# A change to a kernel

A Trainium2 kernel in raw Bass. Each change is traced through the code before it is run; then its result is given, and at the end why.

## The inputs

From the reference program:

~~~python
kernel_name = 'mk_conv_seq_d2_conv_nhwc768_r4_d220d0'
~~~

The reference program's inputs, by name, type and shape:

~~~text
x: float32 [4, 16, 16, 192]
L0_conv_ln1_g: float32 [192]
L0_conv_ln1_b: float32 [192]
L0_conv_qkv_w: float32 [192, 576]
L0_conv_qkv_b: float32 [576]
L0_conv_proj_w: float32 [192, 192]
L0_conv_proj_b: float32 [192]
L0_conv_rel_pos_h: float32 [27, 16]
L0_conv_rel_pos_w: float32 [27, 16]
L0_conv_ln2_g: float32 [192]
L0_conv_ln2_b: float32 [192]
L0_conv_fc1_w: float32 [192, 768]
L0_conv_fc1_b: float32 [768]
L0_conv_fc2_w: float32 [768, 192]
L0_conv_fc2_b: float32 [192]
L1_conv_w1: float32 [2, 8, 24, 24]
L1_conv_b1: float32 [2, 8, 24]
L1_conv_w2: float32 [2, 8, 24, 24]
L1_conv_b2: float32 [2, 8, 24]
~~~

## The kernel

This version passes the check below. Parts that the changes do not touch are left out, as marked.

~~~python
from contextlib import ExitStack
import concourse.bass as bass
from concourse import mybir
import numpy as np
F32 = mybir.dt.float32
F32R = mybir.dt.float32r
ALU = mybir.AluOpType
ACT = mybir.ActivationFunctionType
AX = mybir.AxisListType
B, H, W, C = 4, 16, 16, 192
NH, HD, WS = 12, 16, 14
MLP = 768
EPS = 1e-6
CF = C // 2
NT = B * H * W // 128
HH = NH // 2
WIN = WS * WS
HWIN = WIN // 2
GC = B * WIN
QB, QR, QN = GC, GC + 128, GC + 256
PADB = (WS - 2) * WS
PADR = WS * (WS - 2) + (WS - 2) * 2
KB, KPB = GC, GC + 112
KR = KPB + PADB
KPR = KR + 128
KN = KPR + PADR
BIG = 1e30
NB = 8
BS = C // NB
SHRINK = 0.01
NW = 9
CAS = C + 1
# ... lines 33 to 37 left out
    def key(col, kh, kw):
        for part in range(2):
            k[64 + 4 * kh + part, col] = HD ** 0.5
            k[66 + 4 * kw + part, col] = HD ** 0.5
# ... lines 42 to 114 left out
def bank_order():
    count, place = [0] * 8, {}
    def add(key, bank):
        place[key] = (bank, count[bank])
        count[bank] += 1
    turn = [0]
    def rotate(keys):
        for key in keys:
            add(key, turn[0] % 8)
            turn[0] += 1
# ... lines 125 to 133 left out
        for u in range(6):
            add(("S", h, u), (0, 1, 7)[(6 * h + u) % 3])
            add(("E", h, u), (2, 3, 5)[(6 * h + u) % 3])
        add(("pvg", h), 4)
    for n in range(1, NH + 3):
        if n <= NH:
            add(("mx", n - 1), 6)
        if n >= 4 and n % 2 == 0:
            add(("pvw", n // 2 - 2), 6)
    add("f1c", 7)
    for n in range(2):
        for u in range(2):
            add(("eT", u, n), u)
    add(("wT", 0), 0)
    turn[0] = 1
    rotate([("wT", 1), ("eT", 0, 2), ("eT", 1, 2)])
    rotate([("oT", f, bp) for bp in (2, 0, 1) for f in range(2)])
    rotate([("pr", n) for n in range(4)])
    rotate(["w2T", "b2w", "w2p"])
    rotate([("mT", 0, f) for f in range(2)])
    rotate([("f1", 0, m) for m in range(5)])
    rotate([("mT", 1, f) for f in range(2)])
    rotate([("f1", 0, 5)] + [("f1", 1, m) for m in range(6)])
    rotate([("f2", n) for n in range(4)])
    rotate([("fa", n, f) for n in range(4) for f in (1, 0)])
    rotate([("fb", n) for n in range(4)])
    rotate([("fc", f, p) for f in range(2) for p in range(2)])
    rotate([("m1", f, p) for p in range(3) for f in range(2)])
# ... lines 162 to 166 left out
def build(nc, a):
    place = bank_order()
    ctx = ExitStack()
    with ctx:
        def sb(name, shape, dt=F32):
            return ctx.enter_context(nc.sbuf_tensor(name, shape, dt))
        def sem(name):
            return ctx.enter_context(nc.semaphore(name))
        bank = [ctx.enter_context(nc.psum_tensor(f"bank{i}", [128, 512], F32)) for i in range(8)]
        bank_full = [sem(f"bank_full{i}") for i in range(8)]
        bank_free = [sem(f"bank_free{i}") for i in range(8)]
        def ps(key):
            return bank[place[key][0]]
        def filled(key):
            return bank_full[place[key][0]]
        def emptied(key):
            return bank_free[place[key][0]]
        def is_full(key):
            return bank_full[place[key][0]], place[key][1] + 1
        def is_read(key):
            return bank_free[place[key][0]], place[key][1] + 1
        def is_free(key):
            return bank_free[place[key][0]], place[key][1]
        first = sb("first", [128, 128 + 4 + 6])
# ... lines 191 to 194 left out
        ln2 = sb("ln2", [CF, 2, 2])
# ... lines 196 to 198 left out
        f1b = sb("f1b", [128, 6])
        gelu_warm = sb("gelu_warm", [128, 1])
        f1s = sb("f1s", [128, 6])
# ... lines 202 to 209 left out
        with ExitStack() as early:
            wqkv = early.enter_context(nc.sbuf_tensor("wqkv", [CF, 2, 3 * C], F32))
            early.enter_context(nc.sbuf_tensor("beside_wqkv", [CF, 2 * MLP - 6 * C], F32))
            wf1_raw = early.enter_context(nc.sbuf_tensor("wf1_raw", [CF, 2, MLP], F32))
        wf1 = sb("wf1", [CF, 2, 2, MLP], F32R)
        wf2 = sb("wf2", [128, 6, C])
        half4 = sb("half4", [CF, NB // 2])
        w12 = sb("w12", [CF, 2, 2, 2, BS])
        b1c = sb("b1c", [CF, 2, 2])
        b20c = sb("b20c", [CF, 2])
        b2r = sb("b2r", [128, 2, C])
        NOP, NOK, OWN = 6, 6, 5
        Q_STEPS = [(0, 0), (0, 1), (0, 2)]
        K_STEPS = [(0, 3), (0, 4), (0, 5)]
        R_STEPS = [(1, 2), (1, 3), (1, 4), (1, 5)]
        W_STEPS = [(8, 3), (9, 3), (10, 3), (11, 3)]
        B_STEPS = [(NH, 3), (NH + 1, 1), (NH + 1, 3), (NH + 2, 0), (NH + 2, 3)]
        E_LAG = 15
        negmax = sb("negmax", [128, 2, 16])
        negmax2 = sb("negmax2", [128, 2, 2, 2, 8])
        maxt = sb("maxt", [32, 2, 128], F32R)
        def raw(t):
            return t.bitcast(F32)
        ARENA = 32512
        QF_AT = 8 * QN + 4 * QN + 4 * KN + 2 * WS * 84
        with ExitStack() as last:
            last.enter_context(nc.sbuf_tensor("ahead_of_last", [128, QF_AT], F32))
            q_last = last.enter_context(nc.sbuf_tensor("q_last", [128, QN], F32R))
            k_last = last.enter_context(nc.sbuf_tensor("k_last", [128, KN], F32R))
        arena = sb("arena", [128, ARENA])
        with ExitStack() as scores:
            qop = scores.enter_context(nc.sbuf_tensor("qop", [128, OWN, QN], F32R))
            kop = scores.enter_context(nc.sbuf_tensor("kop", [128, OWN, KN], F32R))
        with ExitStack() as mlp:
            h2t = mlp.enter_context(nc.sbuf_tensor("h2t", [CF, 2, 2, 1024], F32R))
        later = sb("later", [128, OWN * QN + OWN * KN])
        def layout(*items, at=0):
            views = []
            for rows, dims, dt in items:
                n = int(np.prod(dims))
                v = arena[0:rows, at:at + n]
                if dt is not F32:
                    v = v.bitcast(dt)
                names = "abcdefg"[:len(dims)]
                if len(dims) > 1:
                    v = v.rearrange(f"p ({' '.join(names)}) -> p {' '.join(names)}",
                                    **{names[i]: dims[i] for i in range(len(dims))})
                views.append(v)
                at += n
            assert at <= ARENA, at
            return views
# ... lines 261 to 279 left out
        def qo(h):
            return qop[:, h % NOP] if h % NOP < OWN else q_last[:, :]
        def ko(h):
            return kop[:, h % NOK] if h % NOK < OWN else k_last[:, :]
        xn_at = vaug_at + 11 * NH * 32
        xn = arena[:, xn_at:xn_at + NT * C].rearrange("p (t c) -> p t c", t=NT)
        qw = arena[0:CF, xn_at:xn_at + 1024]
        rows_at = xn_at + NT * C
        rows_k = arena[64:128, rows_at:rows_at + KN]
        rows_q = arena[96:128, 0:QN]
        x1_at = 2 * MLP + 2 * 1024
        gl_at = x1_at + 3 * NT * C
        on, onw, rden, rdenw = layout(
            (HWIN, (2, B, C), F32),
            (128, (2, C), F32),
            (HWIN, (2, NH, B), F32),
            (128, (NH, 2), F32), at=gl_at + 6 * 1024)
        ot, x1, x1b, x1n, gl = layout(
            (CF, (2, 1024), F32),
            (128, (NT, C), F32),
# ... lines 300 to 315 left out
        def over(at, rows, a, b):
            return later[0:rows, at:at + a * b].rearrange("p (a b) -> p a b", a=a)
# ... lines 318 to 334 left out
        small_in = sem("small_in")
        weights_in = sem("weights_in")
        relw_in = [sem(f"relw_in{i}") for i in range(2)]
        wqkv_in = sem("wqkv_in")
        bv_in = sem("bv_in")
        rows_in = sem("rows_in")
        late_in = sem("late_in")
        wf1_in = sem("wf1_in")
        wf1_high = sem("wf1_high")
        wf1_scaled = sem("wf1_scaled")
        wf1_split = sem("wf1_split")
        h2_high = sem("h2_high")
        tables_in = sem("tables_in")
        qrows_set = sem("qrows_set")
        qrows_copied = sem("qrows_copied")
        krows_set = [sem(f"krows_set{i}") for i in range(NOK)]
        set_up = sem("set_up")
        zeros_set = sem("zeros_set")
        ones_set = sem("ones_set")
# ... lines 354 to 399 left out
        GROUPS = [(0, 2 * WIN), (2 * WIN, 4 * WIN), (GC, QN)]
        def win(t, piece, b0, nb):
            if piece == "G":
                return t[:, b0 * WIN:(b0 + nb) * WIN].rearrange("p (b h w) -> p b h w", b=nb, h=WS)
            if piece == "B":
                return t[:, QB + b0 * 28:QB + (b0 + nb) * 28].rearrange("p (b h w) -> p b h w", b=nb, h=2)
            return t[:, QR + b0 * 32:QR + (b0 + nb) * 32].rearrange("p (b h w) -> p b h w", b=nb, h=H)
        def nat(t, piece, nb):
            v = t.rearrange("p (b h w) -> p b h w", b=nb, h=H)
            return {"G": v[:, :, 0:WS, 0:WS], "B": v[:, :, WS:H, 0:WS], "R": v[:, :, :, WS:W]}[piece]
# ... lines 410 to 426 left out
        def q_rows(h, part):
            f, j = h // HH, h % HH
            src = q2[j:j + HH * (HD - 1) + 1:HH, f, part, None, :].to_broadcast([HD, 2, QN])
            return raw(qo(h)[32 * part:32 * part + 32]), raw(src)
# ... lines 431 to 454 left out
            def load_maxima(h):
                sp.wait_ge(*is_read(("mx", h)))
                sp.dma_start(raw(qo(h)[126:128, 0:GC]), raw(maxt[0:16, h % 2, 0:HWIN])).then_inc(maxg_loaded[h % 2], 16)
                sp.dma_start(raw(qo(h)[126:128, QB:QN]), raw(maxt[16:32:4, h % 2])).then_inc(maxw_loaded[h % 2], 16)
# ... lines 459 to 478 left out
        def _(pool):
# ... lines 480 to 486 left out
            def scales(ln, t0, n):
                nc.gpsimd.tensor_tensor(rstd[:, ln, t0:t0 + n], veps[:, ln, t0:t0 + n], mhalf[:, 0:n],
                                        ALU.pow).then_inc(rstd_done, 1)
# ... lines 490 to 494 left out
            def halves(row):
                return row.rearrange("n o -> (n o)").rearrange("(f p) -> p f", p=CF)
# ... lines 497 to 515 left out
            def pad_k(f):
                pool.wait_ge(*is_read(("k", f, 2)))
                for at, n in ((KPB + 16, PADB - 16), (KPR, PADR)):
                    nc.gpsimd.tensor_copy(k2[:, f, :, at:at + n],
                                          k2[:, f, :, KPB:KPB + 1].to_broadcast([CF, 2, n])).then_inc(k_padded, 1)
# ... lines 521 to 539 left out
            for f in range(2):
                for j in range(HH):
# ... lines 542 to 559 left out
                    if h == OWN - 1:
                        for c in range(2):
                            pool.dma_start(wf1_raw[:, c], a["fc1_w"][CF * c:CF * c + CF, :]).then_inc(wf1_in, 16)
                        for dst, src in later_inputs[12:]:
                            pool.dma_start(dst, src, allow_slow_non_contiguous=True).then_inc(late_in, 16)
                    if h + 1 < NH:
                        load_k(h + 1)
                    if h < 2:
                        pool.wait_ge(k_padded, 2)
                        pool.wait_ge(krows_set[2 + h], 1)
                        nc.gpsimd.tensor_copy(kop[64:128, 3 + h], rows_k).then_inc(krows_set[3 + h], 1)
                    if h == OWN - 1:
                        pool.wait_ge(krows_set[4], 1)
                        pad_k(1)
            for i in range(NOP):
                pool.wait_ge(r_loaded[i], 16 * len(range(i, HH, NOP)))
            for h in range(NH - NOK, NH):
                pool.wait_ge(k_loaded[h % NOK], 32 * (h // NOK + 1))
            pool.wait_ge(late_in, 15 * 16)
            for t in range(NT):
                nc.gpsimd.tensor_tensor(xt[:, t], xt[:, t], pb[:], ALU.add).then_inc(xpb_done, 1)
            nc.gpsimd.tensor_tensor(wsum[:, 0], w12[:, 1, 0], w12[:, 1, 1], ALU.add).then_inc(wsum_done, 1)
            nc.gpsimd.tensor_tensor(wsum[:, 1], w12[:, 1, 0], w12[:, 1, 1], ALU.subtract).then_inc(wsum_done, 1)
            pool.wait_ge(wsum_done, 2)
            for i in range(2):
                for x in range(2):
                    nc.gpsimd.tensor_tensor(
                        wbd[:, i, x].rearrange("p f (n o) -> p f n o", n=NB // 2),
                        (w12[:, 0, x] if i == 0 else wsum[:, x])[:, :, None].to_broadcast([CF, 2, NB // 2, BS]),
                        half4[:, None, :, None].to_broadcast([CF, 2, NB // 2, BS]), ALU.mult).then_inc(wbd_done, 1)
            pool.wait_ge(wbd_done, 4)
            nc.gpsimd.tensor_tensor(wps[:], wbd[:, 1, 0], wbd[:, 1, 1], ALU.add).then_inc(wps_done, 1)
            pool.wait_ge(*is_full("f1c"))
            for dst, name in stage_tables:
                pool.dma_start(dst, a[name]).then_inc(tables_in, 16)
            for c in range(2):
                pool.wait_ge(wf1_high, 2 * (c + 1))
                nc.gpsimd.tensor_tensor(wf1_raw[:, c], wf1_raw[:, c], ln2[:, c, 0:1].to_broadcast([CF, MLP]),
                                        ALU.mult).then_inc(wf1_scaled, 1)
            for c in range(2):
                pool.wait_ge(wf1_scaled, c + 1)
                nc.gpsimd.tensor_tensor(wf1[:, 1, c], wf1_raw[:, c], wf1[:, 0, c].bitcast(F32),
                                        ALU.subtract).then_inc(wf1_split, 1)
            nc.gpsimd.tensor_tensor(bsum, b2r[:, 0], b2r[:, 1], ALU.add).then_inc(bsum_done, 1)
            for i in range(2):
                pool.wait_ge(veps_done, 5 + i)
                scales(1, 4 * i, 4)
            for n in range(4):
                pool.wait_ge(*is_read(("pr", n)))
                for t in (2 * n, 2 * n + 1):
                    nc.gpsimd.tensor_tensor(x1b[:, t], x1[:, t], f2b[:], ALU.add).then_inc(x1b_done, 1)
        def grid_read(eng, f, bp, into):
            key = ("hT", bp, f)
            eng.wait_ge(*is_full(key))
            into(win(h1t[:, f], "G", 2 * bp, 2), nat(ps(key)[0:CF, :], "G", 2)).then_inc(h1_grid[f], 1)
        def edges_read(f, bp, into):
            key = ("hT", bp, f)
            into(win(h1t[:, f], "B", 2 * bp, 2), nat(ps(key)[0:CF, :], "B", 2))
            into(win(h1t[:, f], "R", 2 * bp, 2), nat(ps(key)[0:CF, :], "R", 2)).then_inc(emptied(key), 1)
        def outputs_read(eng, copy, f, bp):
            key = ("oT", f, bp)
            eng.wait_ge(*is_full(key))
            if bp < 2:
                ins = copy(nat(ot[:, f, 512 * bp:512 * bp + 512], "G", 2),
                           ps(key)[0:CF, 0:2 * WIN].rearrange("p (b h w) -> p b h w", b=2, h=WS))
            else:
                copy(nat(ot[:, f], "B", B), ps(key)[0:CF, 0:112].rearrange("p (b h w) -> p b h w", b=B, h=2))
                ins = copy(nat(ot[:, f], "R", B),
                           ps(key)[0:CF, 128:256].rearrange("p (b h w) -> p b h w", b=B, h=H))
            ins.then_inc(emptied(key), 1)
        def fa_places(n):
            return (lambda bank: bank[0:CF, 0:400].rearrange("p (t m) -> p t m", t=2)[:, :, 0:128]
                    .rearrange("p t (m h) -> p t m h", m=16),
                    lambda row: row.rearrange("p (m g) -> p m g", m=16)[:, :, 16 * n:16 * n + 16]
                    .rearrange("p m (t h) -> p t m h", t=2))
        def flipped(copy, n, f):
            src = ps(("fa", n, f))[0:CF, 0:400].rearrange("p (t m) -> p t m", t=2)
            dst = an[:, f].rearrange("p (v g) -> p v g", v=NW)[:, :, 16 * n:16 * n + 16]
            return copy(dst.rearrange("p v (t h) -> p t v h", t=2),
                        src[:, :, 128:200].rearrange("p t (v h) -> p t v h", v=NW))
        def ia_places(n):
            if n < 2:
                return (lambda bank: bank[0:CF, 0:448].rearrange("p (t m g) -> p t m g", t=2, m=16),
                        lambda row: row.rearrange("p (m g) -> p m g", m=16)[:, :, 28 * n:28 * n + 28]
                        .rearrange("p m (t g) -> p t m g", t=2))
            return (lambda bank: bank[0:CF, 0:128].rearrange("p (m g) -> p m g", m=16),
                    lambda row: row.rearrange("p (m g) -> p m g", m=16)[:, :, 56:64])
        def by_parity(key):
            return ps(key)[:, 0:2 * C].rearrange("p (j s k) -> p j s k", j=2, s=2)
        def interleaved(t):
            return t[:, :, 0:C].rearrange("p j (k s) -> p j s k", s=2)
        def ib_read(eng, copy, n):
            key = ("ib", n)
            eng.wait_ge(*is_full(key))
            dst = ibq[:, 2 * n:2 * n + 2]
            copy(interleaved(dst), by_parity(key))
            copy(dst[:, :, C:C + 1], by_parity(key)[:, :, 0, 0:1]).then_inc(emptied(key), 1)
        def k_places(key, f, g, part):
            c0, c1 = GROUPS[g]
            src = ps(key)[0:CF, 0:c1 - c0]
            if g < 2:
                return k2[:, f, part, c0:c1], src
            dst = k2[:, f, part, KB:KB + 2 * (KR - KB)].rearrange("p (g c) -> p g c", g=2)[:, :, 0:128]
            return dst, src.rearrange("p (g c) -> p g c", g=2)
# ... lines 664 to 666 left out
            def normalised_odd(i):
                t = 2 * i + 1
                act.wait_ge(nmr_done, i + 1)
                nc.scalar.activation(xn[:, t], xt[:, t], ACT.Identity, scale=rstd[:, 0, t:t + 1],
                                     bias=nmr[:, t:t + 1]).then_inc(xn_odd, 1)
            def scaled(f):
                return lambda dst, src: nc.scalar.activation(dst, src, ACT.Identity, scale=ln1[:, f, 0:1],
                                                             bias=ln1[:, f, 1:2])
# ... lines 675 to 685 left out
            def rel_high(f, axis, p):
                key = ("rel", f, axis, p)
                act.wait_ge(*is_full(key))
                for src, dst in rel_pieces(axis, ps(key)[0:84, :], p, relc[:, f, axis, 0]):
                    ins = nc.scalar.copy(dst, src)
                ins.then_inc(r_high, 1)
# ... lines 692 to 706 left out
            def k_high_part(f, g):
                key = ("k", f, g)
                act.wait_ge(*is_full(key))
                dst, src = k_places(key, f, g, 0)
                nc.scalar.activation(dst, src, ACT.Identity, bias=bqkv[:, 2 + f:3 + f]).then_inc(k_high, 1)
# ... lines 712 to 772 left out
            nc.scalar.copy(w2t.rearrange("p x f c -> p (x f c)"), ps("w2T")[0:CF, 0:4 * CF]).then_inc(emptied("w2T"), 1)
            act.wait_ge(late_in, 15 * 16)
            def h2_high_part(bp):
                for f in range(2):
                    key = ("mT", bp, f)
                    act.wait_ge(*is_full(key))
                    nc.scalar.copy(h2t[:, 0, f, 512 * bp:512 * bp + 512], ps(key)[0:CF, :]).then_inc(h2_high, 1)
# ... lines 780 to 799 left out
            def difference_kept(f, p):
                key, (c0, c1) = ("m1", f, p), ((0, 252), (252, 504), (504, 576))[p]
                act.wait_ge(*is_full(key))
                nc.scalar.copy(od[:, f, c0:c1], ps(key)[0:CF, 256:256 + c1 - c0]).then_inc(od_kept, 1)
            def mixed(f, p):
                c0, c1 = ((0, 252), (252, 504), (504, 576))[p]
                act.wait_ge(*is_read(("m1", f, p)))
                nc.scalar.activation(o1[:, :, f, c0:c1], o1[:, :, f, c0:c1], ACT.Relu).then_inc(o1_done, 1)
# ... lines 808 to 830 left out
        def _(dve):
            def pair_stats(ln, i, src):
                for t in (2 * i, 2 * i + 1):
                    ins = nc.vector.bn_stats(stats[:, ln, t], src[:, t])
                ins.then_inc(stats_done, 1)
            def means_and_variances(ln, t0, n):
                for t in range(t0, t0 + n):
                    ins = nc.vector.bn_aggr(mv[:, ln, t], stats[:, ln, t])
                ins.then_inc(mean_done, 1)
                means[0] += 1
                dve.wait_ge(mean_done, means[0])
                nc.vector.tensor_scalar(veps[:, ln, t0:t0 + n], mv[:, ln, t0:t0 + n, 1], EPS, None,
                                        ALU.add).then_inc(veps_done, 1)
            means = [0]
            nc.vector.memset(vaug[:, :, :, HD:2 * HD], 1.0).then_inc(ones_set, 1)
            def measured(i):
                dve.wait_ge(x_in[i], 16)
                pair_stats(0, i, xt)
                dve.wait_ge(stats_done, i + 1)
                means_and_variances(0, 2 * i, 2)
            def normalised_even(i):
                t = 2 * i
                dve.wait_ge(rstd_done, i + 1)
                nc.vector.scalar_tensor_tensor(nmr[:, t:t + 2], mv[:, 0, t:t + 2, 0], -1.0, rstd[:, 0, t:t + 2],
                                               ALU.mult, ALU.mult).then_inc(nmr_done, 1)
                nc.vector.tensor_scalar(xn[:, t], xt[:, t], mv[:, 0, t, 0:1], rstd[:, 0, t:t + 1], ALU.subtract,
                                        ALU.mult).then_inc(xn_even, 1)
# ... lines 858 to 862 left out
            def scaled(dst, src):
                return nc.vector.tensor_scalar(dst, src, ln1[:, 1, 0:1], ln1[:, 1, 1:2], ALU.mult, ALU.add)
# ... lines 865 to 867 left out
            def rel_low(f, axis, p):
                key = ("rel", f, axis, p)
                dve.wait_ge(r_high, 4 * f + 2 * axis + p + 1)
                part = ps(key)[0:84, :]
                for (src, low), (_, high) in zip(rel_pieces(axis, part, p, relc[:, f, axis, 1]),
                                                 rel_pieces(axis, part, p, relc[:, f, axis, 0])):
                    ins = nc.vector.tensor_tensor(low, src, high.bitcast(F32), ALU.subtract)
                ins.then_inc(emptied(key), 1)
            def q_low(f, g):
                key, (c0, c1) = ("q", f, g), GROUPS[g]
                dve.wait_ge(q_high, 3 * f + g + 1)
                nc.vector.scalar_tensor_tensor(q2[:, f, 1, c0:c1], ps(key)[0:CF, 0:c1 - c0], bqkv[:, f:f + 1],
                                               q2[:, f, 0, c0:c1].bitcast(F32), ALU.add,
                                               ALU.subtract).then_inc(emptied(key), 1)
            def turned(f):
                dve.wait_ge(q_high, 3 * (f + 1))
                nc.vector.tensor_copy(qw.rearrange("p (w b h) -> p b h w", w=W, b=B),
                                      qf[:, f].rearrange("p (b h w) -> p b h w", b=B, h=H)).then_inc(q_turned, 1)
            def k_low(f, g):
                key = ("k", f, g)
                dve.wait_ge(k_high, 3 * f + g + 1)
                dst, src = k_places(key, f, g, 1)
                high, _ = k_places(key, f, g, 0)
                nc.vector.scalar_tensor_tensor(dst, src, bqkv[:, 2 + f:3 + f], high.bitcast(F32), ALU.add,
                                               ALU.subtract).then_inc(emptied(key), 1)
# ... lines 893 to 895 left out
            def values(n):
                key = ("v", n)
                dve.wait_ge(*is_full(key))
                rows, tiles = (HWIN, 2) if n < 4 else ((112, 1), (128, 1))[n - 4]
                t = 2 * n if n < 4 else 4 + n
                nc.vector.tensor_tensor(
                    vaug[0:rows, t:t + tiles, :, 0:HD],
                    ps(key)[0:rows, 0:tiles * C].rearrange("p (t h d) -> p t h d", t=tiles, h=NH),
                    bv[0:rows, None].to_broadcast([rows, tiles, C]).rearrange("p t (h d) -> p t h d", h=NH),
                    ALU.add).then_inc(emptied(key), 1)
# ... lines 906 to 918 left out
            def over_sums(key, src, rd, dst):
                dve.wait_ge(*is_full(key))
                nc.vector.reciprocal(rd, src[:, :, :, HD]).then_inc(rden_done, 1)
                recips[0] += 1
                dve.wait_ge(rden_done, recips[0])
                nc.vector.tensor_tensor(dst, src[:, :, :, 0:HD], rd[:, :, :, None].to_broadcast(list(dst.shape)),
                                        ALU.mult).then_inc(emptied(key), 1)
            def tokens_g(u, n):
                key = ("eT", u, n)
                over_sums(key, ps(key)[0:HWIN, :].rearrange("p (h b d) -> p h b d", h=4, b=B),
                          rden[:, u, 4 * n:4 * n + 4],
                          on[:, u].rearrange("p b (h d) -> p h b d", h=NH)[:, 4 * n:4 * n + 4])
            def tokens_w(n):
                key, hs = ("wT", n), (8, 4)[n]
                over_sums(key, ps(key)[:, 0:64 * hs].rearrange("p (h g d) -> p h g d", h=hs, g=2),
                          rdenw[:, 8 * n:8 * n + hs],
                          onw.rearrange("p g (h d) -> p h g d", h=NH)[:, 8 * n:8 * n + hs])
            def second_half(n, u):
                if (n, u) in Q_STEPS:
                    q_low(1, Q_STEPS.index((n, u)))
                if (n, u) == Q_STEPS[-1]:
                    turned(1)
                if (n, u) in K_STEPS:
                    k_low(1, K_STEPS.index((n, u)))
                if (n, u) in R_STEPS:
                    rel_low(1, *divmod(R_STEPS.index((n, u)), 2))
            dve.wait_ge(set_up, 5)
            for n in range(1, 6):
                values(n)
            for n in range(NH + 3):
                for u in range(6):
# ... lines 950 to 959 left out
                    if u > 0:
                        second_half(n, u - 1)
                    if u == 5 and 4 <= n <= NH + 2 and n % 2 == 0:
                        i = (n - 4) // 2
                        key = ("pvw", i)
                        dve.wait_ge(*is_full(key))
                        nc.vector.tensor_copy(evw[:, i], ps(key)[:, 0:128]).then_inc(emptied(key), 1)
                    if n in (NH, NH + 1) and u in (2, 4):
                        tokens_g(u // 2 - 1, n - NH)
                    if n == NH + 1 and u == 5:
                        tokens_w(0)
                if n < NH:
                    dve.wait_ge(*is_read(("S", n, 4)))
                    dve.wait_ge(*is_read(("S", n, 5)))
                    if n >= 2:
                        dve.wait_ge(*is_full(("mx", n - 2)))
                    whole, parts = negmax[:, n % 2], negmax2[:, n % 2]
                    whole = whole.rearrange("p (a b) -> p a b", a=2)
                    nc.vector.tensor_copy(parts[:, :, 0].bitcast(F32R), whole).then_inc(max_high, 1)
                    dve.wait_ge(max_high, n + 1)
                    nc.vector.tensor_tensor(parts[:, :, 1], whole, parts[:, :, 0], ALU.subtract).then_inc(max_split, 1)
                second_half(n, 5)
            dve.wait_ge(*is_full("f1c"))
            nc.vector.tensor_tensor(f1s[:], ps("f1c")[:, 0:6], f1b[:], ALU.add).then_inc(emptied("f1c"), 1)
            tokens_w(1)
            for u in range(2):
                tokens_g(u, 2)
            for bp in (2, 0, 1):
                outputs_read(dve, nc.vector.tensor_copy, 1, bp)
            dve.wait_ge(xpb_done, NT)
            def residual(n):
                key = ("pr", n)
                dve.wait_ge(*is_full(key))
                nc.vector.tensor_tensor(x1[:, 2 * n:2 * n + 2], ps(key)[:, 0:2 * C].rearrange("p (t c) -> p t c", t=2),
                                        xt[:, 2 * n:2 * n + 2], ALU.add).then_inc(emptied(key), 1)
            def x1_normalised(i):
                dve.wait_ge(rstd_done, 5 + i)
                for t in range(4 * i, 4 * i + 4):
                    ins = nc.vector.tensor_scalar(x1n[:, t], x1[:, t], mv[:, 1, t, 0:1], rstd[:, 1, t:t + 1],
                                                  ALU.subtract, ALU.mult)
                ins.then_inc(x1n_done, 1)
            def h2_low_part(bp):
                for f in range(2):
                    key = ("mT", bp, f)
                    dve.wait_ge(h2_high, 2 * bp + f + 1)
                    nc.vector.tensor_tensor(h2t[:, 1, f, 512 * bp:512 * bp + 512], ps(key)[0:CF, :],
                                            h2t[:, 0, f, 512 * bp:512 * bp + 512].bitcast(F32),
                                            ALU.subtract).then_inc(emptied(key), 1)
            for n in range(2):
                residual(n)
                dve.wait_ge(*is_read(("pr", n)))
                pair_stats(1, n, x1)
            dve.wait_ge(stats_done, 6)
            means_and_variances(1, 0, 4)
            residual(2)
            x1_normalised(0)
            residual(3)
            dve.wait_ge(late_in, 15 * 16)
            h2_low_part(0)
            dve.wait_ge(*is_full("w2p"))
            dve.wait_ge(wps_done, 1)
            nc.vector.tensor_tensor(wab[:, 0], ps("w2p")[0:CF, 0:2 * CF].rearrange("p (f c) -> p f c", f=2),
                                    wbd[:, 1, 0], ALU.add)
            nc.vector.tensor_tensor(wab[:, 1], ps("w2p")[0:CF, 2 * CF:4 * CF].rearrange("p (f c) -> p f c", f=2),
                                    wps[:], ALU.add).then_inc(emptied("w2p"), 1)
            dve.wait_ge(*is_full("b2w"))
            dve.wait_ge(bsum_done, 1)
            nc.vector.tensor_tensor(bs, ps("b2w")[:, 0:C], bsum, ALU.add).then_inc(emptied("b2w"), 1)
            for n in range(2, 4):
                dve.wait_ge(*is_read(("pr", n)))
# ... lines 1030 to 1040 left out
            def halves_summed(key, other, places, to):
                dve.wait_ge(*is_full(key))
                dve.wait_ge(*is_read(other))
                src, dst = places
                nc.vector.tensor_tensor(dst(to[:, 0]), src(ps(key)), dst(half1), ALU.add).then_inc(summed, 1)
            def halves_subtracted(key, places, to):
                src, dst = places
                return nc.vector.tensor_tensor(dst(to[:, 1]), src(ps(key)), dst(half1), ALU.subtract)
# ... lines 1049 to 1103 left out
        def _(pe):
            mm = nc.tensor.matmul
            def kept_busy(passes):
                for _ in range(passes):
                    mm(bank[7][:, 0:128], zeros[:], zeros[:], start=True, stop=True)
# ... lines 1109 to 1111 left out
            def tokens_turned(bp):
                for i in (2 * bp, 2 * bp + 1):
                    for t, done in ((2 * i, xn_even), (2 * i + 1, xn_odd)):
                        pe.wait_ge(done, i + 1)
                        for f in range(2):
                            key, at = ("hT", bp, f), 128 * (t - 4 * bp)
                            ins = nc.tensor.transpose(ps(key)[0:CF, at:at + 128], xn[:, t, CF * f:CF * f + CF], ident)
                            if t == 4 * bp + 3:
                                ins.then_inc(filled(key), 1)
                    if i == 0:
                        kept_busy(3)
            def rel(f, axis, p):
                pe.wait_ge(q_high, 3 * (f + 1))
                if axis == 1:
                    pe.wait_ge(q_turned, f + 1)
                pe.wait_ge(relw_in[axis], 16)
                qb = qf[:, f].rearrange("p (b h w) -> p b h w", b=B, h=H)
                key = ("rel", f, axis, p)
                pe.wait_ge(*is_free(key))
                for i in range(8):
                    r = 8 * p + i
                    rhs = qb[:, :, r, :] if axis == 0 else qw[:, 64 * r:64 * r + 64]
                    ins = mm(ps(key)[0:84, 64 * i:64 * i + 64], relw[:, axis, r % WS], rhs, start=True, stop=True)
                ins.then_inc(filled(key), 1)
            def values(n):
                key = ("v", n)
                pe.wait_ge(*is_free(key))
                for c in range(2):
                    pe.wait_ge(h1_grid[c], 1)
                spans = [(HWIN * (2 * n + t), HWIN) for t in range(2)] if n < 4 else [((QB, 112), (QR, 128))[n - 4]]
                for t, (c0, rows) in enumerate(spans):
                    for c in range(2):
                        ins = mm(ps(key)[0:rows, C * t:C * t + C], h1t[:, c, c0:c0 + rows], wqkv[:, c, 2 * C:3 * C],
                                 start=c == 0, stop=c == 1)
                ins.then_inc(filled(key), 1)
            def product(name, f, g):
                key, (c0, c1), x = (name, f, g), GROUPS[g], "qk".index(name)
                pe.wait_ge(*is_free(key))
                for c in range(2):
                    if g < 2:
                        pe.wait_ge(h1_grid[c], g + 1)
                    else:
                        pe.wait_ge(*is_read(("hT", 0, c)))
                        pe.wait_ge(*is_read(("hT", 1, c)))
                for c in range(2):
                    ins = mm(ps(key)[0:CF, 0:c1 - c0], wqkv[:, c, C * x + CF * f:C * x + CF * f + CF],
                             h1t[:, c, c0:c1], start=c == 0, stop=c == 1)
                ins.then_inc(filled(key), 1)
            tokens_turned(0)
            kept_busy(6)
# ... lines 1162 to 1165 left out
            values(0)
            pe.wait_ge(set_up, 2)
            for name in "qk":
                for g in (1, 2):
                    product(name, 0, g)
            for n in range(4):
                rel(0, *divmod(n, 2))
            for n in range(1, 6):
                values(n)
            def bias_through_fc1(m):
                if m == 0:
                    pe.wait_ge(wf1_in, 32)
                    pe.wait_ge(late_in, 15 * 16)
                    pe.wait_ge(*is_free("f1c"))
                for c in range(2):
                    ins = mm(ps("f1c")[:, m:m + 1], wf1_raw[:, c, 128 * m:128 * m + 128], ln2[:, c, 1:2],
                             start=c == 0, stop=c == 1)
                if m == 5:
                    ins.then_inc(filled("f1c"), 1)
            def maxima(h):
                o = h % NOP
                for u in range(6):
                    key = ("S", h, u)
                    if u == 0:
                        if h < OWN:
                            pe.wait_ge(q_first[o], 32)
                        else:
                            pe.wait_ge(q_loaded[o], 32 * (h // NOP + (o == OWN)))
                        if h == OWN:
                            pe.wait_ge(qrows_copied, 32)
                        pe.wait_ge(r_loaded[o], 16 * (h // NOP + 1))
                        pe.wait_ge(k_loaded[h % NOK], 32 * (h // NOK + 1))
                        pe.wait_ge(krows_set[h % NOK], 16 if h % NOK == OWN else 1)
                    pe.wait_ge(*is_free(key))
                    if u < 4:
                        for t in range(2):
                            c0 = WIN * u + HWIN * t
                            ins = mm(ps(key)[0:HWIN, WIN * t:WIN * t + WIN], qo(h)[0:126, c0:c0 + HWIN],
                                     ko(h)[0:126, WIN * u:WIN * u + WIN], start=True, stop=True)
                    else:
                        q0, k0, k1 = ((QB, KB, KR), (QR, KR, KN))[u - 4]
                        ins = mm(ps(key)[:, 0:k1 - k0], qo(h)[0:126, q0:q0 + 128], ko(h)[0:126, k0:k1],
                                 start=True, stop=True)
                    ins.then_inc(filled(key), 1)
                    yield
            def shifted(h):
                o = h % NOP
                for u in range(6):
# ... lines 1214 to 1216 left out
                    if u == 4:
                        pe.wait_ge(maxw_loaded[h % 2], 16 * (h // 2 + 1))
                    pe.wait_ge(*is_free(key))
                    if u < 4:
                        chunks = [(WIN * u + HWIN * c, HWIN, WIN * c) for c in range(2)]
# ... lines 1222 to 1247 left out
            def values_w(i):
# ... lines 1249 to 1252 left out
                for c in range(3):
                    for e in range(2):
                        for g, (src, own, pad) in enumerate(((pwb, 112, 84), (pwr, 128, 96))):
                            rows, tile = (own, 8 + g) if c == 0 else (pad, 10)
                            q0 = 32 * (2 * e + g)
                            ins = mm(ps(key)[q0:q0 + 32, 0:128], vaug[0:rows, tile, 2 * i + e],
                                     src[0:rows, e, 128 * c:128 * c + 128], start=c == 0, stop=c == 2)
                ins.then_inc(filled(key), 1)
            def max_rows(h):
                key = ("mx", h)
                pe.wait_ge(*is_free(key))
                pe.wait_ge(max_split, h + 1)
                nc.tensor.transpose(ps(key)[0:32, 0:128], negmax2[:, h % 2].rearrange("p a t b -> p (a t b)"),
                                    ident[:]).then_inc(filled(key), 1)
            def tokens_g(u, n):
                key = ("eT", u, n)
                pe.wait_ge(*is_free(key))
                pe.wait_ge(*is_read(("pvg", 4 * n + 3)))
                for i in range(4):
                    ins = nc.tensor.transpose(ps(key)[0:HWIN, 128 * i:128 * i + 128],
                                              ev[:, 4 * n + i, HWIN * u:HWIN * u + HWIN], ident[:])
                ins.then_inc(filled(key), 1)
            def tokens_w(n):
                key, pairs = ("wT", n), (range(0, 4), range(4, 6))[n]
                pe.wait_ge(*is_free(key))
                pe.wait_ge(*is_read(("pvw", pairs[-1])))
                for i, p in enumerate(pairs):
                    ins = nc.tensor.transpose(ps(key)[:, 128 * i:128 * i + 128], evw[:, p], ident[:])
                ins.then_inc(filled(key), 1)
            pe.wait_ge(v_padded, 1)
            pe.wait_ge(qrows_copied, 16)
            for n in range(NH + 3):
                first = maxima(n) if n < NH else None
                for u in range(6):
                    m, e = divmod(6 * n + u - E_LAG, 6)
                    if 0 <= m < NH and e == 0:
                        second = shifted(m)
                    if first:
                        next(first)
                    if (n, u) in Q_STEPS:
                        product("q", 1, Q_STEPS.index((n, u)))
                    if (n, u) in K_STEPS:
                        product("k", 1, K_STEPS.index((n, u)))
                    if (n, u) in R_STEPS:
                        rel(1, *divmod(R_STEPS.index((n, u)), 2))
                    if (n, u) in B_STEPS:
                        bias_through_fc1(B_STEPS.index((n, u)))
                    if 0 <= m < NH:
                        next(second)
                    if e == 0 and 1 <= m <= NH:
                        values_g(m - 1, 1)
                    if u == 1 and 1 <= n <= NH:
                        max_rows(n - 1)
                    if u == 4 and n >= 4 and n % 2 == 0:
                        values_w(n // 2 - 2)
                    if e == 5 and 0 <= m < NH:
                        values_g(m, 0)
                    if n in (NH, NH + 1) and u in (2, 4):
                        tokens_g(u // 2 - 1, n - NH)
                    if n == NH + 1 and u == 5:
                        tokens_w(0)
            bias_through_fc1(5)
            tokens_w(1)
            for u in range(2):
                tokens_g(u, 2)
            for bp in (2, 0, 1):
                for f in range(2):
                    key = ("oT", f, bp)
                    pe.wait_ge(*is_free(key))
                    for k in (("eT", 0, 2), ("eT", 1, 2)) if bp < 2 else (("wT", 0), ("wT", 1)):
                        pe.wait_ge(*is_read(k))
                    for i in range(4 if bp < 2 else 2):
# ... lines 1325 to 1328 left out
                        else:
                            ins = nc.tensor.transpose(ps(key)[0:CF, 128 * i:128 * i + 128],
                                                      onw[:, i, CF * f:CF * f + CF], ident[:])
                    ins.then_inc(filled(key), 1)
            pe.wait_ge(late_in, 15 * 16)
            pe.wait_ge(weights_in, 32)
            for n in range(4):
                key = ("pr", n)
                pe.wait_ge(*is_free(key))
                for f in range(2):
                    pe.wait_ge(*is_read(("oT", f, 2)))
                    pe.wait_ge(*is_read(("oT", f, n // 2)))
                for t in range(2):
                    for c in range(2):
                        ins = mm(ps(key)[:, C * t:C * t + C], ot[:, c, 128 * (2 * n + t):128 * (2 * n + t) + 128],
                                 wproj[:, c], start=c == 0, stop=c == 1)
                ins.then_inc(filled(key), 1)
            pe.wait_ge(wbd_done, 4)
            pe.wait_ge(*is_free("w2T"))
            for i in range(4):
                ins = nc.tensor.transpose(ps("w2T")[0:CF, CF * i:CF * i + CF], wbd[:, 1, i // 2, i % 2],
                                          ident[0:CF, 0:CF])
            ins.then_inc(filled("w2T"), 1)
            pe.wait_ge(*is_free("b2w"))
            for f in range(2):
                ins = mm(ps("b2w")[:, CF * f:CF * f + CF], b20c[:, f:f + 1].to_broadcast([CF, 128]), wbd[:, 1, 1, f],
                         start=True, stop=True)
            ins.then_inc(filled("b2w"), 1)
            pe.wait_ge(*is_free("w2p"))
            pe.wait_ge(*is_read("w2T"))
            for i in range(4):
                ins = mm(ps("w2p")[0:CF, CF * i:CF * i + CF], w2t[:, i // 2, i % 2], wbd[:, 1, 1, i % 2],
                         start=True, stop=True)
            ins.then_inc(filled("w2p"), 1)
            def normalised_t(bp):
                pe.wait_ge(x1n_done, bp + 1)
                for f in range(2):
                    key = ("mT", bp, f)
                    pe.wait_ge(*is_free(key))
                    for t in range(4):
                        ins = nc.tensor.transpose(ps(key)[0:CF, 128 * t:128 * t + 128],
                                                  x1n[:, 4 * bp + t, CF * f:CF * f + CF], ident[:])
                    ins.then_inc(filled(key), 1)
            def hidden(n, ms):
                for m in ms:
                    key = ("f1", n, m)
                    pe.wait_ge(*is_free(key))
                    for i, (x, w, c) in enumerate(((0, 0, 0), (0, 1, 0), (0, 0, 1), (0, 1, 1), (1, 0, 0), (1, 0, 1))):
                        if x == 0:
                            pe.wait_ge(h2_high, 2 * n + c + 1)
                        else:
                            pe.wait_ge(*is_read(("mT", n, c)))
                        ins = mm(ps(key)[:, :], wf1[:, w, c, 128 * m:128 * m + 128],
                                 h2t[:, x, c, 512 * n:512 * n + 512], start=i == 0, stop=i == 5)
                    ins.then_inc(filled(key), 1)
            pe.wait_ge(wf1_split, 2)
            normalised_t(0)
            hidden(0, range(0, 5))
# ... lines 1387 to 1389 left out
            for n in range(4):
                key = ("f2", n)
                pe.wait_ge(*is_free(key))
                for m in range(6):
                    pe.wait_ge(*is_read(("f1", n // 2, m)))
                for t in range(2):
                    for m in range(6):
                        ins = mm(ps(key)[:, C * t:C * t + C], gl[:, m, 128 * (2 * n + t):128 * (2 * n + t) + 128],
                                 wf2[:, m], start=m == 0, stop=m == 5)
                ins.then_inc(filled(key), 1)
            pe.wait_ge(tables_in, 6 * 16)
            for n in range(4):
# ... lines 1402 to 1409 left out
            def over_channels(key, n, s, src):
                if s == 0:
                    pe.wait_ge(*is_free(key))
                for t in range(2):
                    j, at = 2 * n + t, C * t + CF * s
                    ins = mm(ps(key)[:, at:at + CF], src[:, s, 128 * j:128 * j + 128], cas[:, s],
                             start=True, stop=True)
                if s == 1:
                    ins.then_inc(filled(key), 1)
# ... lines 1419 to 1493 left out
_INS = {"x": "x", "L0_conv_ln1_g": "ln1_g", "L0_conv_ln1_b": "ln1_b", "L0_conv_qkv_w": "qkv_w",
# ... lines 1495 to 1498 left out
def kernel(**inputs):
# ... lines 1500 to 1504 left out
    def by_dim(v):
        return np.ascontiguousarray(v.reshape(*v.shape[:-1], 6, HH, HD).swapaxes(-1, -2).reshape(v.shape))
    given["qkv_w_dj"] = np.concatenate([by_dim(given["qkv_w"])[:, :2 * C], given["qkv_w"][:, 2 * C:]], 1)
    given["qkv_b_dj"] = np.ascontiguousarray(by_dim(given["qkv_b"]).reshape(6, CF).T)
    def spread(v):
        out = np.zeros((HD, HH, WS, WS, HH), np.float32)
        at = np.arange(WS)[:, None] - np.arange(WS)[None] + WS - 1
        for j in range(HH):
            out[:, j, :, :, j] = v[at].transpose(2, 0, 1)
        return out.reshape(CF, WS, WS * HH)
# ... lines 1515 to 1523 left out
    for name, v in {**given, **tables()}.items():
        arrays[f"in_{name}"] = v
        aps[name] = nc.dram_tensor(f"in_{name}", v.shape, mybir.dt.from_np(v.dtype), kind="ExternalInput").ap()
    aps["scratch"] = nc.dram_tensor("scratch", (B, H, W, C), F32, kind="Internal").ap()
    aps["out"] = nc.dram_tensor("out_dram", (B, H, W, C), F32, kind="ExternalOutput").ap()
# ... lines 1529 to 1532 left out
~~~

## The check

Each version is built for the chip and then run in the instruction-level simulator with its race detector on. The run must end, and the outputs must be finite and agree with the reference within bounds. A version can fail by a data race, a semaphore race, a deadlock, NaN or inf, wrong values, a read of memory that it has not written, or a refusal by the build. The simulator fills memory that was never written with NaN and refuses most reads of bytes that still belong to an earlier tile.

## Change 1, to the kernel above

~~~diff
--- before.py
+++ after.py
@@ -140,7 +140,6 @@
             add(("mx", n - 1), 6)
         if n >= 4 and n % 2 == 0:
             add(("pvw", n // 2 - 2), 6)
-    add("f1c", 7)
     for n in range(2):
         for u in range(2):
             add(("eT", u, n), u)
@@ -149,7 +148,7 @@
     rotate([("wT", 1), ("eT", 0, 2), ("eT", 1, 2)])
     rotate([("oT", f, bp) for bp in (2, 0, 1) for f in range(2)])
     rotate([("pr", n) for n in range(4)])
-    rotate(["w2T", "b2w", "w2p"])
+    rotate(["w2T", "b2w", "w2p", "f1c"])
     rotate([("mT", 0, f) for f in range(2)])
     rotate([("f1", 0, m) for m in range(5)])
     rotate([("mT", 1, f) for f in range(2)])
@@ -223,7 +222,7 @@
         K_STEPS = [(0, 3), (0, 4), (0, 5)]
         R_STEPS = [(1, 2), (1, 3), (1, 4), (1, 5)]
         W_STEPS = [(8, 3), (9, 3), (10, 3), (11, 3)]
-        B_STEPS = [(NH, 3), (NH + 1, 1), (NH + 1, 3), (NH + 2, 0), (NH + 2, 3)]
+        L_STEPS = [(NH, 5), (NH + 1, 1)]
         E_LAG = 15
         negmax = sb("negmax", [128, 2, 16])
         negmax2 = sb("negmax2", [128, 2, 2, 2, 8])
@@ -287,6 +286,7 @@
         rows_at = xn_at + NT * C
         rows_k = arena[64:128, rows_at:rows_at + KN]
         rows_q = arena[96:128, 0:QN]
+        wf1_f32, = layout((CF, (2, MLP), F32))
         x1_at = 2 * MLP + 2 * 1024
         gl_at = x1_at + 3 * NT * C
         on, onw, rden, rdenw = layout(
@@ -341,7 +341,7 @@
         late_in = sem("late_in")
         wf1_in = sem("wf1_in")
         wf1_high = sem("wf1_high")
-        wf1_scaled = sem("wf1_scaled")
+        wf1_again = sem("wf1_again")
         wf1_split = sem("wf1_split")
         h2_high = sem("h2_high")
         tables_in = sem("tables_in")
@@ -576,6 +576,8 @@
             for h in range(NH - NOK, NH):
                 pool.wait_ge(k_loaded[h % NOK], 32 * (h // NOK + 1))
             pool.wait_ge(late_in, 15 * 16)
+            for c in range(2):
+                pool.dma_start(wf1_f32[:, c], a["fc1_w"][CF * c:CF * c + CF, :]).then_inc(wf1_again, 16)
             for t in range(NT):
                 nc.gpsimd.tensor_tensor(xt[:, t], xt[:, t], pb[:], ALU.add).then_inc(xpb_done, 1)
             nc.gpsimd.tensor_tensor(wsum[:, 0], w12[:, 1, 0], w12[:, 1, 1], ALU.add).then_inc(wsum_done, 1)
@@ -589,17 +591,9 @@
                         half4[:, None, :, None].to_broadcast([CF, 2, NB // 2, BS]), ALU.mult).then_inc(wbd_done, 1)
             pool.wait_ge(wbd_done, 4)
             nc.gpsimd.tensor_tensor(wps[:], wbd[:, 1, 0], wbd[:, 1, 1], ALU.add).then_inc(wps_done, 1)
-            pool.wait_ge(*is_full("f1c"))
+            pool.wait_ge(*is_full(("pvw", NH // 2 - 1)))
             for dst, name in stage_tables:
                 pool.dma_start(dst, a[name]).then_inc(tables_in, 16)
-            for c in range(2):
-                pool.wait_ge(wf1_high, 2 * (c + 1))
-                nc.gpsimd.tensor_tensor(wf1_raw[:, c], wf1_raw[:, c], ln2[:, c, 0:1].to_broadcast([CF, MLP]),
-                                        ALU.mult).then_inc(wf1_scaled, 1)
-            for c in range(2):
-                pool.wait_ge(wf1_scaled, c + 1)
-                nc.gpsimd.tensor_tensor(wf1[:, 1, c], wf1_raw[:, c], wf1[:, 0, c].bitcast(F32),
-                                        ALU.subtract).then_inc(wf1_split, 1)
             nc.gpsimd.tensor_tensor(bsum, b2r[:, 0], b2r[:, 1], ALU.add).then_inc(bsum_done, 1)
             for i in range(2):
                 pool.wait_ge(veps_done, 5 + i)
@@ -933,6 +927,10 @@
                 over_sums(key, ps(key)[:, 0:64 * hs].rearrange("p (h g d) -> p h g d", h=hs, g=2),
                           rdenw[:, 8 * n:8 * n + hs],
                           onw.rearrange("p g (h d) -> p h g d", h=NH)[:, 8 * n:8 * n + hs])
+            def fc1_low(c):
+                dve.wait_ge(wf1_high, 2 * (c + 1))
+                nc.vector.scalar_tensor_tensor(wf1[:, 1, c], wf1_raw[:, c], ln2[:, c, 0:1], wf1[:, 0, c].bitcast(F32),
+                                               ALU.mult, ALU.subtract).then_inc(wf1_split, 1)
             def second_half(n, u):
                 if (n, u) in Q_STEPS:
                     q_low(1, Q_STEPS.index((n, u)))
@@ -966,6 +964,8 @@
                         nc.vector.tensor_copy(evw[:, i], ps(key)[:, 0:128]).then_inc(emptied(key), 1)
                     if n in (NH, NH + 1) and u in (2, 4):
                         tokens_g(u // 2 - 1, n - NH)
+                    if (n, u) in L_STEPS:
+                        fc1_low(L_STEPS.index((n, u)))
                     if n == NH + 1 and u == 5:
                         tokens_w(0)
                 if n < NH:
@@ -979,8 +979,6 @@
                     dve.wait_ge(max_high, n + 1)
                     nc.vector.tensor_tensor(parts[:, :, 1], whole, parts[:, :, 0], ALU.subtract).then_inc(max_split, 1)
                 second_half(n, 5)
-            dve.wait_ge(*is_full("f1c"))
-            nc.vector.tensor_tensor(f1s[:], ps("f1c")[:, 0:6], f1b[:], ALU.add).then_inc(emptied("f1c"), 1)
             tokens_w(1)
             for u in range(2):
                 tokens_g(u, 2)
@@ -1015,6 +1013,8 @@
             x1_normalised(0)
             residual(3)
             dve.wait_ge(late_in, 15 * 16)
+            dve.wait_ge(*is_full("f1c"))
+            nc.vector.tensor_tensor(f1s[:], ps("f1c")[:, 0:6], f1b[:], ALU.add).then_inc(emptied("f1c"), 1)
             h2_low_part(0)
             dve.wait_ge(*is_full("w2p"))
             dve.wait_ge(wps_done, 1)
@@ -1172,16 +1172,6 @@
                 rel(0, *divmod(n, 2))
             for n in range(1, 6):
                 values(n)
-            def bias_through_fc1(m):
-                if m == 0:
-                    pe.wait_ge(wf1_in, 32)
-                    pe.wait_ge(late_in, 15 * 16)
-                    pe.wait_ge(*is_free("f1c"))
-                for c in range(2):
-                    ins = mm(ps("f1c")[:, m:m + 1], wf1_raw[:, c, 128 * m:128 * m + 128], ln2[:, c, 1:2],
-                             start=c == 0, stop=c == 1)
-                if m == 5:
-                    ins.then_inc(filled("f1c"), 1)
             def maxima(h):
                 o = h % NOP
                 for u in range(6):
@@ -1295,8 +1285,6 @@
                         product("k", 1, K_STEPS.index((n, u)))
                     if (n, u) in R_STEPS:
                         rel(1, *divmod(R_STEPS.index((n, u)), 2))
-                    if (n, u) in B_STEPS:
-                        bias_through_fc1(B_STEPS.index((n, u)))
                     if 0 <= m < NH:
                         next(second)
                     if e == 0 and 1 <= m <= NH:
@@ -1311,7 +1299,6 @@
                         tokens_g(u // 2 - 1, n - NH)
                     if n == NH + 1 and u == 5:
                         tokens_w(0)
-            bias_through_fc1(5)
             tokens_w(1)
             for u in range(2):
                 tokens_g(u, 2)
@@ -1360,6 +1347,14 @@
                 ins = mm(ps("w2p")[0:CF, CF * i:CF * i + CF], w2t[:, i // 2, i % 2], wbd[:, 1, 1, i % 2],
                          start=True, stop=True)
             ins.then_inc(filled("w2p"), 1)
+            pe.wait_ge(wf1_again, 32)
+            pe.wait_ge(late_in, 15 * 16)
+            pe.wait_ge(*is_free("f1c"))
+            for m in range(6):
+                for c in range(2):
+                    ins = mm(ps("f1c")[:, m:m + 1], wf1_f32[:, c, 128 * m:128 * m + 128], ln2[:, c, 1:2],
+                             start=c == 0, stop=c == 1)
+            ins.then_inc(filled("f1c"), 1)
             def normalised_t(bp):
                 pe.wait_ge(x1n_done, bp + 1)
                 for f in range(2):
~~~

### Trace

1. Hunks in order.
- `bank_order`: `add("f1c", 7)` goes; `"f1c"` joins the rotation after `"w2p"`. Banks and counts of later keys shift.
- `B_STEPS` becomes `L_STEPS = [(NH, 5), (NH + 1, 1)]`.
- New view `wf1_f32`, arena columns 0..1535, 96 rows.
- Semaphore `wf1_scaled` becomes `wf1_again`.
- Pool: two DMAs of `fc1_w` into `wf1_f32`; the wait before the tables becomes `is_full(("pvw", 5))`; the scaling and splitting of `wf1` leave.
- DVE: new `fc1_low`, called at `L_STEPS`; the `f1s` add moves to just before `h2_low_part(0)`.
- PE: `bias_through_fc1` leaves; 12 matmuls from `wf1_f32` follow `w2p`.

2. Banks by hand. `turn` restarts at 1: `wT1`=1, `eT02`=2, `eT12`=3; the `oT` keys (0,2)=4, (1,2)=5, (0,0)=6, (1,0)=7, (0,1)=0, (1,1)=1; `pr`=2,3,4,5; `w2T`=6, `b2w`=7, `w2p`=0, `f1c`=1; `mT00`=2, `mT01`=3; `f1(0,0..4)`=4,5,6,7,0; `mT10`=1, `mT11`=2; `f1(0,5)`=3. The PE fills `w2p`, then `f1c`, then `normalised_t(0)`, which is the rotation order. Bank 7 loses an entry that the PE no longer fills, so its counts stay true.

3. Does the new spacing close a cycle? `f1c` in bank 1 needs `oT(1,1)` read; DVE does that in `outputs_read(dve, ..., 1, bp)` before any residual. `mT00` needs `pr0`, `mT01` needs `pr1`, `f1(0,0)` needs `pr2`, `f1(0,1)` needs `pr3`: all residuals, which precede `h2_low_part(0)`. `f1(0,2)` needs `w2T`, copied by ACT. `f1(0,3)` and `f1(0,4)` need `b2w` and `w2p`, read by DVE after `h2_low_part(0)`, itself needing only `mT0` and ACT. `mT10` needs `f1c`, read by DVE earlier still. From `mT10` on, keys eight apart keep the same relative order with everything behind it. No cycle.

4. Can DVE stick on the moved `dve.wait_ge(*is_full("f1c"))`? The PE reaches `f1c` after `pr`, `w2T`, `b2w`, `w2p`. These need `wbd_done`, ACT's copy of `w2T` and DVE's earlier reads, nothing that DVE does after this wait. `wf1_again` ≥ 32 comes from two Pool DMAs issued before the `xpb_done` adds, for which DVE waits earlier anyway. The chain runs forward only.

5. Who owns the bytes of `wf1_raw`? In `early`, `wqkv` takes 1152 columns, `beside_wqkv` 384 and `wf1_raw` 1536; `wf1` over the freed space is 3072. So `wf1[:, 1]` lies exactly on `wf1_raw` and `fc1_low` writes in place. Does anything still need the raw weights afterwards? The bias matmuls did, and they now read `wf1_f32`. ACT's reads for the high part finish by `dve.wait_ge(wf1_high, 2 * (c + 1))`, the same guard that Pool had for its in-place write.

6. Is `fc1_low` legal and reachable? Input 0 is F32, the scalar `ln2[:, c, 0:1]` is [96, 1], input 1 is an F32 bitcast, the output F32R; `q_low` uses that same operand form. All start at partition 0, so the quadrant hazard of the Trainium skill's VectorE page does not arise. Two tensor inputs exclude the 2x_2P mode, whose split access order makes overlapping operands dangerous; here input and output match element for element. Trips: c=0 at (12,5) needs `wf1_high` 2, c=1 at (13,1) needs 4. `W_STEPS` ends at (11,3), so ACT need not wait for those DVE steps. Arithmetic is unchanged: product, then minus the high part. `wf1_split` still reaches 2 for `pe.wait_ge(wf1_split, 2)`.

7. Is `ln2` loaded when DVE reads it? Pool had waited for `late_in`; `fc1_low` does not. ACT's producer of `wf1_high` is left out; it must use the same gain for the subtraction to make sense, and its increments order its reads before DVE. Its own wait is not printed, so this rests on unchanged code.

8. Arena columns 0..1535. Their former holder is in a partly omitted layout. `QF_AT = 8 * QN + 4 * QN + 4 * KN + ...` begins with 8·QN, the size of `relc` as indexed by f, axis and part. QN = 784+256 = 1040, so 1536 columns lie within the f=0 half of `relc`, 4160 columns. Could a row load still read it? Pool first waits `r_loaded[i]` ≥ 16 for i=0..5, one load for each head of f=0. Each covers that head's rows, and the DMA increment reaching 16 means the whole load is finished. `rows_q` is at partitions 96..127 and misses rows 0..95.

9. Who writes there before the PE reads? `x1_at = 2 * MLP + 2 * 1024`, and the layout puts `ot` (2·1024) right before `x1`, so `ot` starts at 1536: the first 2·MLP columns stand outside that layout. `on` and its neighbours start at `gl_at + 6 * 1024`. The remaining layout lines are left out; no printed line writes that span in the interval. The PE waits 32 on `wf1_again`, two DMAs of 16, so a partial count cannot pass.

10. Do the tables now arrive too soon? `pvw` 5 is filled at (14,4). The last `shifted(11)` step has 6n+u−15 = 71, at (14,2), and `values_g(11, 1)` comes at (14,3). Between (14,4) and the old `f1c` fill the PE did only the last bias column and met no further wait. The new wait thus orders the same score and value reads before the tables. Bank 6 is filled by the PE in order, so another key cannot satisfy this count early.

11. `f1s` and its readers. The add reads `f1b` after `late_in` and inside a full-bank wait. ACT's consumer is left out, but the `f1` products with x=1 wait `is_read(("mT", n, c))`, whose DVE work now follows the add. Thus `f1` being full sits behind the add in DVE order. An unseen ACT wait on `f1c` near the GELU would be satisfied too.

12. The removed Pool waits guarded only the removed operations. `bsum` still precedes the `veps_done` waits, so `b2w` gets its addend. The PSUM groups in `f1c` run column by column, one open at a time, as before.

13. Weighing: no fault follows from the printed lines. The riskiest access is the DMA into `wf1_f32` over `relc`; the `r_loaded` waits close it, with `x1_at` showing the span set aside. Residual risk lies in left-out layouts and ACT waits. The forecast is a pass.

Verdict before the run: it passes the check (chance of passing: 82 in 100).

### Result

The version passed the check. It also gave the right result on a Trainium2 chip.

## Why change 1 passed

A near version read memory that it had not written, or went out of bounds:

~~~text
RuntimeError: Attempt to read data for sbuf tensor wf1_raw (id: 25) accessed memory that's potentially conflicting with
  - wf1 (line 171, 
~~~

From that version to this one:

~~~diff
--- before.py
+++ after.py
@@ -287,4 +287,5 @@
         rows_k = arena[64:128, rows_at:rows_at + KN]
         rows_q = arena[96:128, 0:QN]
+        wf1_f32, = layout((CF, (2, MLP), F32))
         x1_at = 2 * MLP + 2 * 1024
         gl_at = x1_at + 3 * NT * C
@@ -341,4 +342,5 @@
         wf1_in = sem("wf1_in")
         wf1_high = sem("wf1_high")
+        wf1_again = sem("wf1_again")
         wf1_split = sem("wf1_split")
         h2_high = sem("h2_high")
@@ -575,4 +577,6 @@
                 pool.wait_ge(k_loaded[h % NOK], 32 * (h // NOK + 1))
             pool.wait_ge(late_in, 15 * 16)
+            for c in range(2):
+                pool.dma_start(wf1_f32[:, c], a["fc1_w"][CF * c:CF * c + CF, :]).then_inc(wf1_again, 16)
             for t in range(NT):
                 nc.gpsimd.tensor_tensor(xt[:, t], xt[:, t], pb[:], ALU.add).then_inc(xpb_done, 1)
@@ -1344,10 +1348,10 @@
                          start=True, stop=True)
             ins.then_inc(filled("w2p"), 1)
-            pe.wait_ge(wf1_in, 32)
+            pe.wait_ge(wf1_again, 32)
             pe.wait_ge(late_in, 15 * 16)
             pe.wait_ge(*is_free("f1c"))
             for m in range(6):
                 for c in range(2):
-                    ins = mm(ps("f1c")[:, m:m + 1], wf1_raw[:, c, 128 * m:128 * m + 128], ln2[:, c, 1:2],
+                    ins = mm(ps("f1c")[:, m:m + 1], wf1_f32[:, c, 128 * m:128 * m + 128], ln2[:, c, 1:2],
                              start=c == 0, stop=c == 1)
             ins.then_inc(filled("f1c"), 1)
~~~

The place most at risk is the raw fc1 weight. In the space of `early`, `wqkv` takes 1152 columns, `beside_wqkv` 384 and `wf1_raw` 1536, and `wf1` then takes all 3072. So `wf1[:, 1]` lies exactly on `wf1_raw`, and `fc1_low` overwrites the raw weights in place. That DVE write now comes at (12, 5) and (13, 1), while the bias matmuls move behind `w2p`.

Before the change the bias matmuls read `wf1_raw` first, and Pool waited for `is_full("f1c")` before it overwrote those bytes. That order is gone.

A fresh copy keeps the new order right: Pool loads `fc1_w` again into `wf1_f32`, the PE waits `pe.wait_ge(wf1_again, 32)` for both DMAs of 16, and the matmuls read `wf1_f32`.

The near version still read `wf1_raw` there. Its message names a read of `wf1_raw` in conflict with `wf1`; the reader is the bias matmul, since its operand, its wait and the reload are all that differ, and `fc1_low` reads `wf1_raw` in the version that passed too. The deciding rule, that bytes since written as `wf1` may not be read under the name `wf1_raw`, is taken from the message; the overlay comes from the code.

The trace in hindsight. The forecast was right. Step 5 decided it: the overlay and "they now read `wf1_f32`"; its sums recount.

Step 12 is false where it says the removed Pool waits "guarded only the removed operations": `is_full("f1c")` also stood before the kept `stage_tables` loads. Step 10 had shown that the `pvw` 5 wait replaces it.

Steps 6 (ACT's use of `W_STEPS`), 7 (ACT's wait for `ln2`), 8 (`relc` at column 0), 9 (`ot` at 1536) and 11 (when `f1b` has arrived, and ACT's reader of `f1s`) rested on left-out lines. The run and the chip's right result show no fault at those places; they do not confirm the assumed layout.

To carry over. When a reader is moved later and the write over its source moves to another engine, check which tensor owns those bytes at the reader's new place, and that a fresh copy has its own wait.
